# A change to a kernel

A Trainium2 kernel in Tile. Each change is traced through the code before it is run; then its result is given, and at the end why.

## The inputs

From the reference program:

~~~python
kernel_name = 'mk_gps_d1_gnn_r16_6ddc1e'
~~~

The reference program's inputs, by name, type and shape:

~~~text
x: float32 [6250, 256]
src: int32 [100000]
dst: int32 [100000]
L0_gnn_W1: float32 [256, 256]
L0_gnn_b1: float32 [256]
L0_gnn_W2: float32 [256, 256]
L0_gnn_att_src: float32 [256]
L0_gnn_att_dst: float32 [256]
L0_gnn_b2: float32 [256]
L0_mix_w_qkv: float32 [1536, 256]
L0_mix_w_out: float32 [256, 512]
L0_mix_b_out: float32 [256]
L0_ffn_Wg: float32 [256, 8]
L0_ffn_bg: float32 [8]
L0_ffn_W1: float32 [8, 256, 512]
L0_ffn_b1: float32 [8, 512]
L0_ffn_W2: float32 [8, 512, 256]
L0_ffn_b2: float32 [8, 256]
~~~

## The kernel

This version passes the check below.

~~~python
from contextlib import ExitStack
import concourse.bass as bass
import concourse.tile as tile
from concourse import mybir
from concourse._compat import with_exitstack
from concourse.masks import make_identity
FP = mybir.dt.float32
BF = mybir.dt.bfloat16
I32 = mybir.dt.int32
U16 = mybir.dt.uint16
AF = mybir.ActivationFunctionType
ALU = mybir.AluOpType
AX = mybir.AxisListType
PSUM = bass.MemoryType.PSUM
DVE = mybir.EngineType.DVE
P = 128
BIG = 1.0e30
def row_broadcast(ap, n):
    return bass.AP(tensor=ap.tensor, offset=ap.offset, ap=[[0, P], [1, n]])
@with_exitstack
def graph_block(
    ctx: ExitStack,
    tc: tile.TileContext,
    x: bass.AP,
    src: bass.AP,
    dst: bass.AP,
    gnn_W1: bass.AP,
    gnn_b1: bass.AP,
    gnn_W2: bass.AP,
    att_src: bass.AP,
    att_dst: bass.AP,
    gnn_b2: bass.AP,
    w_qkv: bass.AP,
    w_out: bass.AP,
    b_out: bass.AP,
    Wg: bass.AP,
    bg: bass.AP,
    f_W1: bass.AP,
    f_b1: bass.AP,
    f_W2: bass.AP,
    f_b2: bass.AP,
    out: bass.AP,
):
    nc = tc.nc
    N, D = x.shape
    E = src.shape[0]
    NX, _, H = f_W1.shape
    HEADS, DH = 8, 64
    INNER = HEADS * DH
    EPS = 1e-5
    NB = (N + P - 1) // P
    FULL = N // P
    LAST = N - FULL * P
    EP = 125
    EC = E // EP
    assert EP * EC == E and D == 2 * P and INNER == 4 * P and H == 4 * P
    G = 8
    NT = -(-((E + NB * (P - 1)) // P) // G) * G
    NGRP = NT // G
    NS = 8
    HT = NT // 2
    assert HT <= 512 and NB <= P
    def rows(i):
        return P if i < FULL else LAST
    const = ctx.enter_context(tc.tile_pool(name="const", bufs=1))
    keep = ctx.enter_context(tc.tile_pool(name="keep", bufs=1))
    dram = ctx.enter_context(tc.tile_pool(name="dram", bufs=1, space=bass.MemoryType.DRAM))
    ident = const.tile([P, P], FP, name="ident")
    make_identity(nc, ident)
    iota_f = const.tile([P, P], FP, name="iota_f")
    nc.gpsimd.iota(iota_f, pattern=[[1, P]], base=0, channel_multiplier=0, allow_small_or_imprecise_dtypes=True)
    iota_v = const.tile([P, P], FP, name="iota_v")
    nc.gpsimd.iota(iota_v, pattern=[[1, P]], base=P, channel_multiplier=0, allow_small_or_imprecise_dtypes=True)
    pcol = const.tile([P, 1], FP, name="pcol")
    nc.gpsimd.iota(pcol, pattern=[[0, 1]], base=0, channel_multiplier=1, allow_small_or_imprecise_dtypes=True)
    ones = const.tile([P, P], FP, name="ones")
    nc.vector.memset(ones, 1.0)
    eps_t = const.tile([P, 1], FP, name="eps_t")
    nc.vector.memset(eps_t, EPS)
    b1_bc = const.tile([P, D], FP, name="b1_bc")
    nc.scalar.dma_start(b1_bc, row_broadcast(gnn_b1, D))
    b2_bc = const.tile([P, D], FP, name="b2_bc")
    nc.scalar.dma_start(b2_bc, row_broadcast(gnn_b2, D))
    xres = keep.tile([P, NB, D], FP, name="xres")
    RW = D + 2
    dinv = keep.tile([P, NB], FP, name="dinv")
    srcidx = keep.tile([P, NT], I32, name="srcidx")
    dlx = keep.tile([P, NT], FP, name="dlx")
    pen = keep.tile([P, NT], FP, name="pen")
    blk_i = keep.tile([1, NT], I32, name="blk_i")
    OHT = keep.tile([NB, NT], FP, name="OHT")
    w2x = keep.tile([P, 2, D + 2], FP, name="w2x")
    ytab = dram.tile([N, D], FP, name="ytab")
    gtab = dram.tile([N, RW], FP, name="gtab")
    slots = [dram.tile([P * NT, 1], I32, name=f"slots{k}") for k in range(NS)]
    with ExitStack() as s1:
        edge = s1.enter_context(tc.tile_pool(name="edge", bufs=1))
        e2 = s1.enter_context(tc.tile_pool(name="e2", bufs=2))
        dense = s1.enter_context(tc.tile_pool(name="dense", bufs=1))
        d2 = s1.enter_context(tc.tile_pool(name="d2", bufs=2))
        ps1 = s1.enter_context(tc.tile_pool(name="ps1", bufs=1, space=PSUM))
        dst_i = edge.tile([EP, EC], I32, name="dst_i")
        nc.sync.dma_start(dst_i, dst.rearrange("(p c) -> p c", c=EC))
        src_i = edge.tile([EP, EC], I32, name="src_i")
        nc.sync.dma_start(src_i, src.rearrange("(p c) -> p c", c=EC))
        XL = 12
        for i in range(0, FULL, XL):
            nc.sync.dma_start(
                xres[:, i : i + XL, :], x[i * P : (i + XL) * P, :].rearrange("(i p) d -> p i d", p=P)
            )
        nc.sync.dma_start(xres[:LAST, FULL, :], x[FULL * P :, :])
        w1 = dense.tile([P, 2, D], FP, name="w1")
        nc.scalar.dma_start(w1, gnn_W1.rearrange("(k p) d -> p k d", p=P))
        nc.scalar.dma_start(w2x[:, :, 0:D], gnn_W2.rearrange("(k p) d -> p k d", p=P))
        att = dense.tile([P, 2, 2], FP, name="att")
        nc.scalar.dma_start(att[:, :, 0:1], att_src.rearrange("(k p x) -> p k x", p=P, x=1))
        nc.scalar.dma_start(att[:, :, 1:2], att_dst.rearrange("(k p x) -> p k x", p=P, x=1))
        wq = dense.tile([P, 4, D], FP, name="wq")
        nc.scalar.dma_start(wq, w_qkv[0:INNER, :].rearrange("(j p) c -> p j c", p=P))
        wo = dense.tile([P, 2, INNER], FP, name="wo")
        nc.scalar.dma_start(wo, w_out.rearrange("(o p) c -> p o c", p=P))
        bo = dense.tile([1, D], FP, name="bo")
        nc.scalar.dma_start(bo, b_out.rearrange("(x d) -> x d", x=1))
        merged = edge.tile([P, NT], I32, name="merged")
        nc.gpsimd.memset(merged, 0)
        for k in range(NS):
            nc.scalar.dma_start(slots[k].rearrange("(p t) x -> p (t x)", p=P), merged)
        blk_f = edge.tile([EP, EC], FP, name="blk_f")
        dl_i = edge.tile([EP, EC], I32, name="dl_i")
        dl_f = edge.tile([EP, EC], FP, name="dl_f")
        nc.vector.tensor_single_scalar(dl_i, dst_i, P - 1, op=ALU.bitwise_and)
        nc.vector.tensor_copy(dl_f, dl_i)
        nc.vector.tensor_single_scalar(dst_i, dst_i, 7, op=ALU.logical_shift_right)
        nc.vector.tensor_copy(blk_f, dst_i)
        pk = src_i
        nc.vector.tensor_scalar(pk, src_i, 8, P, op0=ALU.logical_shift_left, op1=ALU.bitwise_or)
        nc.vector.tensor_tensor(pk, pk, dl_i, op=ALU.bitwise_or)
        onesE = edge.tile([EP, EC], FP, name="onesE")
        nc.gpsimd.memset(onesE, 1.0)
        pos = edge.tile([EP, EC], FP, name="pos")
        nc.vector.memset(pos, 0.0)
        cnt = edge.tile([EP, NB], FP, name="cnt")
        for b in range(NB):
            oh = e2.tile([EP, EC], BF, name="oh")
            nc.vector.tensor_scalar(oh, blk_f, float(b), None, op0=ALU.is_equal)
            run = e2.tile([EP, EC], FP, name="run")
            nc.vector.tensor_tensor_scan(run, onesE, oh, 0.0, op0=ALU.mult, op1=ALU.add)
            nc.vector.copy_predicated(pos, oh.bitcast(U16), run)
            nc.scalar.copy(cnt[:, b : b + 1], run[:, EC - 1 : EC])
        upper = edge.tile([EP, EP], FP, name="upper")
        nc.vector.tensor_scalar(upper, iota_f[:EP, :EP], pcol[:EP], None, op0=ALU.is_gt)
        before = ps1.tile([EP, NB], FP, name="small")
        nc.tensor.matmul(before, upper, cnt, start=True, stop=True)
        base = edge.tile([EP, NB], FP, name="base")
        nc.vector.tensor_copy(base, before)
        total = ps1.tile([P, NB], FP, name="small")
        nc.tensor.matmul(total, ones[:EP, :], cnt, start=True, stop=True)
        nt_i = edge.tile([P, NB], I32, name="nt_i")
        nc.vector.tensor_scalar(nt_i, total, float(P - 1), None, op0=ALU.add)
        nc.vector.tensor_single_scalar(nt_i, nt_i, 7, op=ALU.logical_shift_right)
        bounds = edge.tile([P, 2, NB], FP, name="bounds")
        nt_f = edge.tile([P, NB], FP, name="nt_f")
        nc.vector.tensor_copy(nt_f, nt_i)
        nc.vector.tensor_tensor_scan(bounds[:, 1, :], ones[:, :NB], nt_f, 0.0, op0=ALU.mult, op1=ALU.add)
        nc.vector.tensor_sub(bounds[:, 0, :], bounds[:, 1, :], nt_f)
        nc.vector.scalar_tensor_tensor(
            base, bounds[:EP, 0, :], float(P), base, op0=ALU.mult, op1=ALU.add
        )
        nc.vector.tensor_scalar(base, base, -1.0, None, op0=ALU.add)
        for b in range(NB):
            oh = e2.tile([EP, EC], BF, name="oh")
            nc.vector.tensor_scalar(oh, blk_f, float(b), None, op0=ALU.is_equal)
            nc.vector.scalar_tensor_tensor(pos, oh, base[:, b : b + 1], pos, op0=ALU.mult, op1=ALU.add)
        pos_i = dst_i
        addr = edge.tile([EP, EC], I32, name="addr")
        nc.vector.tensor_copy(pos_i, pos)
        nc.vector.tensor_single_scalar(dl_i, pos_i, P - 1, op=ALU.bitwise_and)
        nc.vector.tensor_single_scalar(pos_i, pos_i, 7, op=ALU.logical_shift_right)
        nc.vector.scalar_tensor_tensor(addr, dl_i, float(NT), pos_i, op0=ALU.mult, op1=ALU.add)
        for c in range(EC):
            nc.gpsimd.indirect_dma_start(
                out=slots[c % NS][:, :],
                out_offset=bass.IndirectOffsetOnAxis(ap=addr[:, c : c + 1], axis=0),
                in_=pk[:, c : c + 1],
                in_offset=None,
            )
        nc.vector.memset(bounds[:, 1, NB - 1 : NB], 1.0e9)
        bcol = edge.tile([NB, 2], FP, name="bcol")
        for j in range(2):
            pt = ps1.tile([P, P], FP, name="small")
            nc.tensor.transpose(pt[:NB, :], bounds[:, j, :], ident)
            nc.vector.tensor_copy(bcol[:, j : j + 1], pt[:NB, 0:1])
        blk_t = edge.tile([P, NT], FP, name="blk_t")
        iota_t = blk_t[:NB, :]
        nc.gpsimd.iota(iota_t, pattern=[[1, NT]], base=0, channel_multiplier=0, allow_small_or_imprecise_dtypes=True)
        nc.vector.tensor_scalar(OHT, iota_t, bcol[:, 0:1], None, op0=ALU.is_ge)
        nc.vector.scalar_tensor_tensor(OHT, iota_t, bcol[:, 1:2], OHT, op0=ALU.is_lt, op1=ALU.mult)
        bval = edge.tile([NB, P], FP, name="bval")
        nc.vector.tensor_scalar(bval, ones[:NB, :], pcol[:NB], None, op0=ALU.mult)
        for h in range(2):
            pb = ps1.tile([P, HT], FP, name="small")
            nc.tensor.matmul(pb, bval, OHT[:, h * HT : (h + 1) * HT], start=True, stop=True)
            nc.vector.tensor_copy(blk_t[:, h * HT : (h + 1) * HT], pb)
        nc.vector.tensor_copy(blk_i, blk_t[0:1, :])
        nc.vector.memset(pen[:, 0:1], -BIG)
        nc.vector.tensor_tensor(pen[:, 1:], blk_t[:, 1:], blk_t[:, : NT - 1], op=ALU.not_equal)
        nc.vector.tensor_scalar(pen[:, 1:], pen[:, 1:], -BIG, None, op0=ALU.mult)
        iota_b = edge.tile([P, P], BF, name="iota_b")
        nc.vector.tensor_copy(iota_b, iota_f)
        deg = ps1.tile([P, NB], FP, name="deg")
        KD = 8
        for c0 in range(0, EC, KD):
            ohd = e2.tile([EP, KD, P], BF, name="ohd")
            ohb = e2.tile([EP, KD, NB], BF, name="ohb")
            nc.vector.tensor_tensor(
                ohb, iota_f[:EP, None, :NB].to_broadcast([EP, KD, NB]),
                blk_f[:, c0 : c0 + KD, None].to_broadcast([EP, KD, NB]), op=ALU.is_equal,
            )
            for k in range(KD):
                c = c0 + k
                nc.vector.tensor_scalar(ohd[:, k, :], iota_b[:EP], dl_f[:, c : c + 1], None, op0=ALU.is_equal)
                nc.tensor.matmul(deg, ohd[:, k, :], ohb[:, k, :], start=(c == 0), stop=(c == EC - 1))
        sdeg = edge.tile([P, NB], FP, name="sdeg")
        nc.scalar.activation(sdeg, deg, AF.Sqrt, bias=ones[:, 0:1], scale=1.0)
        nc.vector.reciprocal(dinv, sdeg)
        mv = dense.tile([P, NB, 2], FP, name="mv")
        nc.vector.memset(mv[:, NB - 1, :], 1.0)
        rstd = dense.tile([P, NB], FP, name="rstd")
        for i in range(NB):
            n = rows(i)
            st = d2.tile([P, 6], FP, name="st")
            nc.vector.bn_stats(st[:n], xres[:n, i, :])
            nc.vector.bn_aggr(mv[:n, i, :], st[:n])
        nc.scalar.activation(rstd, mv[:, :, 1], AF.Sqrt, bias=eps_t, scale=1.0)
        nc.vector.reciprocal(rstd, rstd)
        wkvT = dense.tile([P, 2, 2 * INNER], FP, name="wkvT")
        for j in range(8):
            wr = d2.tile([P, D], FP, name="wr")
            nc.scalar.dma_start(wr, w_qkv[INNER + j * P : INNER + (j + 1) * P, :])
            pt = ps1.tile([P, 2, P], FP, name="tp", bufs=2)
            for k in range(2):
                nc.tensor.transpose(pt[:, k, :], wr[:, k * P : (k + 1) * P], ident)
            nc.scalar.copy(wkvT[:, :, j * P : (j + 1) * P], pt)
        wmean = dense.tile([P, 2, 2 * HEADS], FP, name="wmean")
        for k in range(2):
            wk3 = wkvT[:, k, :].rearrange("p (h d) -> p h d", d=DH)
            nc.vector.tensor_reduce(wmean[:, k, :], wk3, AX.X, ALU.add)
            nc.vector.tensor_scalar(wmean[:, k, :], wmean[:, k, :], 1.0 / DH, None, op0=ALU.mult)
            nc.vector.tensor_tensor(
                wk3, wk3, wmean[:, k, :, None].to_broadcast([P, 2 * HEADS, DH]), op=ALU.subtract
            )
        woT = dense.tile([P, 4, D], FP, name="woT")
        for j in range(4):
            pt = ps1.tile([P, 2, P], FP, name="tp", bufs=2)
            for o in range(2):
                nc.tensor.transpose(pt[:, o, :], wo[:, o, j * P : (j + 1) * P], ident)
            nc.scalar.copy(woT[:, j, :], pt.rearrange("p o c -> p (o c)"))
        w2T = dense.tile([P, 2, D], FP, name="w2T")
        for o in range(2):
            pt = ps1.tile([P, 2, P], FP, name="tp", bufs=2)
            for k in range(2):
                nc.tensor.transpose(pt[:, k, :], w2x[:, k, o * P : (o + 1) * P], ident)
            nc.scalar.copy(w2T[:, o, :], pt.rearrange("p k c -> p (k c)"))
        for k in range(2):
            pa = ps1.tile([P, 2], FP, name="small")
            for o in range(2):
                nc.tensor.matmul(pa, w2T[:, o, k * P : (k + 1) * P], att[:, o, :], start=(o == 0), stop=(o == 1))
            nc.scalar.copy(w2x[:, k, D : D + 2], pa)
        def normed_T(i):
            n = rows(i)
            xn = d2.tile([P, D], FP, name="xn")
            nc.vector.tensor_scalar(
                xn[:n], xres[:n, i, :], mv[:n, i, 0:1], rstd[:n, i : i + 1], op0=ALU.subtract, op1=ALU.mult
            )
            pt = ps1.tile([P, 2, P], FP, name="tp", bufs=2)
            for k in range(2):
                nc.tensor.transpose(pt[:, k, :n], xn[:n, k * P : (k + 1) * P], ident[:n, :n])
            xnT = d2.tile([P, 2, P], FP, name="xnT")
            nc.scalar.copy(xnT[:, :, :n], pt[:, :, :n])
            return xnT
        dots = ps1.tile([P, 4, P], FP, name="dots")
        for i in range(NB):
            n = rows(i)
            xnT = normed_T(i)
            pw = ps1.tile([P, D], FP, name="xw")
            for k in range(2):
                nc.tensor.matmul(pw[:n], xnT[:, k, :n], w1[:, k, :], start=(k == 0), stop=(k == 1))
            y = d2.tile([P, D], FP, name="y")
            nc.vector.tensor_scalar(y[:n], pw[:n], dinv[:n, i : i + 1], None, op0=ALU.mult)
            nc.sync.dma_start(ytab[i * P : i * P + n, :], y[:n])
            kv = ps1.tile([P, 2, INNER], FP, name="kv")
            for k in range(2):
                for s in range(2):
                    nc.tensor.matmul(
                        kv[:n, s, :], xnT[:, k, :n], wkvT[:, k, s * INNER : (s + 1) * INNER],
                        start=(k == 0), stop=(k == 1),
                    )
            sq = d2.tile([P, 2, INNER], FP, name="sq")
            nc.scalar.activation(sq[:n], kv[:n], AF.Square)
            var = d2.tile([P, 2, HEADS], FP, name="var")
            nc.vector.tensor_reduce(
                var[:n].rearrange("p s h -> p (s h)"),
                sq[:n].rearrange("p s (h d) -> p (s h) d", d=DH), AX.X, ALU.add,
            )
            nc.vector.tensor_scalar(var[:n], var[:n], 1.0 / DH, EPS, op0=ALU.mult, op1=ALU.add)
            rr = d2.tile([P, HEADS], FP, name="rr")
            nc.vector.tensor_tensor(rr[:n], var[:n, 0, :], var[:n, 1, :], op=ALU.mult)
            nc.scalar.activation(rr[:n], rr[:n], AF.Sqrt)
            nc.vector.reciprocal(rr[:n], rr[:n])
            kk = d2.tile([P, INNER], FP, name="kk")
            nc.scalar.copy(kk[:n], kv[:n, 0, :])
            vv = d2.tile([P, INNER], FP, name="vv")
            nc.vector.tensor_tensor(
                vv[:n].rearrange("p (h d) -> p h d", d=DH),
                kv[:n, 1, :].rearrange("p (h d) -> p h d", d=DH),
                rr[:n, :, None].to_broadcast([n, HEADS, DH]), op=ALU.mult,
            )
            for j in range(4):
                nc.tensor.matmul(
                    dots[:, j, :], vv[:n, j * P : (j + 1) * P], kk[:n, j * P : (j + 1) * P],
                    start=(i == 0 and j == 0), stop=(i == NB - 1), skip_group_check=True,
                )
        dT = dense.tile([P, 4, P], FP, name="dT")
        nc.gpsimd.memset(dT, 0.0)
        for s in range(2):
            h = slice(s * DH, (s + 1) * DH)
            nc.vector.tensor_scalar(dT[h, :, h], dots[h, :, h], 1.0 / N, None, op0=ALU.mult)
        bp = dense.tile([P, 4, D], FP, name="bp")
        for j in range(4):
            pw = ps1.tile([P, D], FP, name="xw")
            nc.tensor.matmul(pw, dT[:, j, :], woT[:, j, :], start=True, stop=True)
            nc.scalar.copy(bp[:, j, :], pw)
        wm = dense.tile([P, 2, D], FP, name="wm")
        for k in range(2):
            pw = ps1.tile([P, D], FP, name="xw")
            for j in range(4):
                nc.tensor.matmul(pw, wq[:, j, k * P : (k + 1) * P], bp[:, j, :], start=(j == 0), stop=(j == 3))
            nc.scalar.copy(wm[:, k, :], pw)
        for i in range(NB):
            n = rows(i)
            xnT = normed_T(i)
            pw = ps1.tile([P, D], FP, name="xw")
            for k in range(2):
                nc.tensor.matmul(pw[:n], xnT[:, k, :n], wm[:, k, :], start=(k == 0), stop=False)
            nc.tensor.matmul(pw[:n], ones[0:1, :n], bo, start=False, stop=True)
            nc.vector.tensor_tensor(xres[:n, i, :], pw[:n], xres[:n, i, :], op=ALU.add)
        for k in range(NS):
            part = e2.tile([P, NT], I32, name="part")
            tc.keep_in_program_order(nc.sync.dma_start(part, slots[k].rearrange("(p t) x -> p (t x)", p=P)))
            if k == 0:
                tc.keep_in_program_order(nc.vector.tensor_copy(merged, part))
            else:
                tc.keep_in_program_order(nc.vector.tensor_tensor(merged, merged, part, op=ALU.bitwise_or))
        nc.vector.tensor_single_scalar(srcidx, merged, 8, op=ALU.logical_shift_right)
        nc.vector.tensor_single_scalar(merged, merged, 255, op=ALU.bitwise_and)
        nc.vector.tensor_copy(dlx, merged)
    def block_registers(g):
        _, v = nc.values_load_multi_w_load_instructions(
            blk_i[0:1, g * G : (g + 1) * G], engines=(DVE,), min_val=0, max_val=NB - 1,
            skip_runtime_bounds_check_because="each tile's block is a sum over a one-hot of NB blocks",
        )
        return v
    small = ctx.enter_context(tc.tile_pool(name="small", bufs=1))
    accp = tc.alloc_tile_pool(name="accp", bufs=1, side="right")
    acc = accp.tile([P, NB, RW], FP, name="acc")
    nc.vector.memset(acc[:, NB - 1, :], 0.0)
    nc.vector.memset(acc[:, :, 0:1], 1.0)
    nc.sync.dma_start(acc[:, :FULL, 1 : D + 1], ytab[: FULL * P, :].rearrange("(i p) d -> p i d", p=P))
    nc.sync.dma_start(acc[:LAST, FULL, 1 : D + 1], ytab[FULL * P :, :])
    with ExitStack() as s2:
        rp = s2.enter_context(tc.tile_pool(name="rp", bufs=3))
        sp = s2.enter_context(tc.tile_pool(name="sp", bufs=2))
        ps2 = s2.enter_context(tc.tile_pool(name="ps2", bufs=1, space=PSUM))
        for g in range(NGRP):
            R = rp.tile([P, G, D], FP, name="R")
            S = sp.tile([P, G, P], FP, name="S")
            blk = block_registers(g)
            for k in range(G):
                t = g * G + k
                nc.gpsimd.indirect_dma_start(
                    out=R[:, k, :], out_offset=None, in_=ytab[:, :],
                    in_offset=bass.IndirectOffsetOnAxis(ap=srcidx[:, t : t + 1], axis=0),
                )
            for k in range(G):
                t = g * G + k
                nc.vector.tensor_scalar(S[:, k, :], iota_v, dlx[:, t : t + 1], None, op0=ALU.is_equal)
                pa = ps2.tile([P, D], FP, name="agg", bufs=4)
                nc.tensor.matmul(pa, S[:, k, :], R[:, k, :], start=True, stop=True)
                a = acc[:, bass.ds(blk[k], 1), 1 : D + 1].rearrange("p x d -> p (x d)")
                nc.vector.tensor_tensor(a, pa, a, op=ALU.add)
        asad = sp.tile([P, 2, NB], FP, name="asad", bufs=1)
        nc.vector.memset(asad, 0.0)
        for i in range(NB):
            n = rows(i)
            h = sp.tile([P, D], FP, name="h")
            nc.vector.scalar_tensor_tensor(
                h, acc[:, i, 1 : D + 1], dinv[:, i : i + 1], b1_bc, op0=ALU.mult, op1=ALU.add
            )
            pt = ps2.tile([P, 2, P], FP, name="tp", bufs=2)
            for k in range(2):
                nc.tensor.transpose(pt[:, k, :], h[:, k * P : (k + 1) * P], ident)
            hT = sp.tile([P, 2, P], FP, name="hT")
            nc.scalar.activation(hT, pt, AF.Relu)
            pw = ps2.tile([P, D + 2], FP, name="pw", bufs=2)
            for k in range(2):
                nc.tensor.matmul(pw[:n], hT[:, k, :n], w2x[:, k, :], start=(k == 0), stop=(k == 1))
            nc.scalar.copy(acc[:n, i, 1:RW], pw[:n, 0 : D + 1])
            nc.vector.tensor_copy(asad[:n, :, i], pw[:n, D : D + 2])
            nc.sync.dma_start(gtab[i * P : i * P + n, :], acc[:n, i, :])
        lift = small.tile([P, 2, NT], FP, name="lift")
        for j in range(2):
            pt = ps2.tile([P, P], FP, name="tp", bufs=2)
            nc.tensor.transpose(pt[:NB, :], asad[:, j, :], ident)
            aT = sp.tile([NB, P], FP, name="aT")
            nc.vector.tensor_copy(aT, pt[:NB, :])
            for h in range(2):
                pl = ps2.tile([P, HT], FP, name="pw", bufs=2)
                nc.tensor.matmul(pl, aT, OHT[:, h * HT : (h + 1) * HT], start=True, stop=True)
                nc.scalar.copy(lift[:, j, h * HT : (h + 1) * HT], pl)
        low = sp.tile([P, 1], FP, name="low")
        nc.vector.tensor_reduce(low, asad[:, 0, :], AX.X, ALU.min)
        pt = ps2.tile([P, P], FP, name="tp", bufs=2)
        nc.tensor.transpose(pt[0:1, :], low, ident)
        low1 = sp.tile([1, 1], FP, name="low1")
        nc.vector.tensor_reduce(low1, pt[0:1, :], AX.X, ALU.min)
        nc.vector.tensor_scalar(low1, low1, -1.0, None, op0=ALU.add)
        pl = ps2.tile([P, 1], FP, name="pw", bufs=2)
        nc.tensor.matmul(pl, ones[0:1, :], low1, start=True, stop=True)
        lowb = small.tile([P, 1], FP, name="lowb")
        nc.vector.tensor_copy(lowb, pl)
    with ExitStack() as s3:
        rp = s3.enter_context(tc.tile_pool(name="rp3", bufs=3))
        sp = s3.enter_context(tc.tile_pool(name="sp3", bufs=2))
        ps3 = s3.enter_context(tc.tile_pool(name="ps3", bufs=1, space=PSUM))
        prevA = None
        for g in range(NGRP):
            ts = slice(g * G, (g + 1) * G)
            R = rp.tile([P, G, RW], FP, name="R")
            blk = block_registers(g)
            for k in range(G):
                t = g * G + k
                nc.gpsimd.indirect_dma_start(
                    out=R[:, k, :], out_offset=None, in_=gtab[:, :],
                    in_offset=bass.IndirectOffsetOnAxis(ap=srcidx[:, t : t + 1], axis=0),
                )
            ae = R[:, :, D + 1]
            asp = sp.tile([P, G], FP, name="asp")
            nc.vector.tensor_scalar(asp, ae, lowb, None, op0=ALU.subtract)
            W = sp.tile([P, G, P], FP, name="W")
            ST = sp.tile([P, G, P], FP, name="ST")
            mt = sp.tile([P, G], FP, name="mt")
            for h in range(0, G, 4):
                pt = ps3.tile([P, 4, P], FP, name="tp", bufs=2)
                for k in range(h, h + 4):
                    t = g * G + k
                    nc.vector.tensor_scalar(
                        W[:, k, :], iota_v, dlx[:, t : t + 1], asp[:, k : k + 1], op0=ALU.is_equal, op1=ALU.mult
                    )
                    nc.tensor.transpose(pt[:, k - h, :], W[:, k, :], ident)
                nc.vector.tensor_reduce(mt[:, h : h + 4], pt, AX.X, ALU.max)
                nc.scalar.activation(ST[:, h : h + 4, :], pt, AF.Sign)
            AM = sp.tile([P, 2, G], FP, name="AM")
            nc.vector.scalar_tensor_tensor(
                mt, mt, lowb, lift[:, 0, ts], op0=ALU.add, op1=ALU.max
            )
            nc.vector.tensor_tensor_scan(
                AM[:, 0, :], pen[:, ts], mt, 0.0 if prevA is None else prevA[:, 0, G - 1 : G],
                op0=ALU.add, op1=ALU.max,
            )
            if prevA is None:
                nc.vector.tensor_copy(AM[:, 1, 0:1], pen[:, 0:1])
            else:
                nc.vector.tensor_tensor(
                    AM[:, 1, 0:1], prevA[:, 0, G - 1 : G], pen[:, g * G : g * G + 1], op=ALU.add
                )
            nc.vector.tensor_tensor(
                AM[:, 1, 1:G], AM[:, 0, 0 : G - 1], pen[:, g * G + 1 : (g + 1) * G], op=ALU.add
            )
            nc.vector.tensor_tensor(AM[:, 1, :], AM[:, 1, :], lift[:, 0, ts], op=ALU.max)
            prevA = AM
            M = sp.tile([P, 2, G], FP, name="M")
            nc.vector.tensor_tensor(
                M, AM, lift[:, 1, None, ts].to_broadcast([P, 2, G]), op=ALU.add
            )
            nc.vector.scalar_tensor_tensor(M, M, 0.2, M, op0=ALU.mult, op1=ALU.max)
            corr = sp.tile([P, G], FP, name="corr")
            nc.vector.tensor_tensor(corr, M[:, 1, :], M[:, 0, :], op=ALU.subtract)
            nc.scalar.activation(corr, corr, AF.Exp)
            dm = sp.tile([P, G, 2], FP, name="dm")
            nc.vector.tensor_copy(dm[:, :, 0], lift[:, 1, ts])
            nc.vector.tensor_copy(dm[:, :, 1], M[:, 0, :])
            pe = ps3.tile([P, G, 2], FP, name="pe", bufs=2)
            for k in range(G):
                nc.tensor.matmul(pe[:, k, :], ST[:, k, :], dm[:, k, :], start=True, stop=True)
            z = sp.tile([P, G], FP, name="z")
            nc.vector.tensor_tensor(z, pe[:, :, 0], ae, op=ALU.add)
            nc.vector.scalar_tensor_tensor(z, z, 0.2, z, op0=ALU.mult, op1=ALU.max)
            nc.vector.tensor_tensor(z, z, pe[:, :, 1], op=ALU.subtract)
            nc.vector.tensor_scalar(z, z, 30.0, None, op0=ALU.min)
            nc.scalar.activation(z, z, AF.Exp)
            PW = sp.tile([P, G, P], FP, name="PW")
            for k in range(G):
                t = g * G + k
                nc.vector.tensor_scalar(
                    PW[:, k, :], iota_v, dlx[:, t : t + 1], z[:, k : k + 1], op0=ALU.is_equal, op1=ALU.mult
                )
                pa = ps3.tile([P, D + 1], FP, name="agg", bufs=4)
                nc.tensor.matmul(pa, PW[:, k, :], R[:, k, 0 : D + 1], start=True, stop=True)
                a = acc[:, bass.ds(blk[k], 1), 0 : D + 1].rearrange("p x d -> p (x d)")
                nc.vector.scalar_tensor_tensor(a, a, corr[:, k : k + 1], pa, op0=ALU.mult, op1=ALU.add)
    with ExitStack() as s4:
        wp = s4.enter_context(tc.tile_pool(name="wp", bufs=1))
        ps4 = s4.enter_context(tc.tile_pool(name="ps4", bufs=1, space=PSUM))
        HC = H // P
        fw1 = wp.tile([P, 2, NX, H], FP, name="fw1")
        fw2 = wp.tile([P, HC, NX, D], FP, name="fw2")
        for e in range(NX):
            nc.sync.dma_start(fw1[:, :, e, :], f_W1[e].rearrange("(k p) h -> p k h", p=P))
            nc.scalar.dma_start(fw2[:, :, e, :], f_W2[e].rearrange("(c p) d -> p c d", p=P))
        wgs = wp.tile([P, 2, NX], FP, name="wgs")
        nc.sync.dma_start(wgs, Wg.rearrange("(k p) e -> p k e", p=P))
        bg_bc = wp.tile([P, NX], FP, name="bg_bc")
        nc.sync.dma_start(bg_bc, row_broadcast(bg, NX))
        fb2 = wp.tile([NX, D], FP, name="fb2")
        nc.sync.dma_start(fb2, f_b2)
        b1r = wp.tile([NX * HC, P], FP, name="b1r")
        nc.sync.dma_start(b1r, f_b1.rearrange("e (c p) -> (e c) p", p=P))
        b1T = wp.tile([P, NX * HC], FP, name="b1T")
        pt = ps4.tile([P, 2, P], FP, name="tp")
        nc.tensor.transpose(pt[:, 0, : NX * HC], b1r, ident[: NX * HC, : NX * HC])
        nc.scalar.copy(b1T, pt[:, 0, : NX * HC])
        rs = wp.tile([P, NB], FP, name="rs")
        nc.vector.tensor_scalar(rs, acc[:, :, 0], 1e-16, None, op0=ALU.add)
        nc.vector.reciprocal(rs, rs)
        mv2 = wp.tile([P, NB, 2], FP, name="mv2")
        nc.vector.memset(mv2[:, NB - 1, :], 1.0)
        rstd2 = wp.tile([P, NB], FP, name="rstd2")
        with tc.tile_pool(name="xp", bufs=2) as xp:
            for i in range(NB):
                n = rows(i)
                h = xp.tile([P, D], FP, name="h")
                nc.vector.scalar_tensor_tensor(
                    h, acc[:, i, 1 : D + 1], rs[:, i : i + 1], b2_bc, op0=ALU.mult, op1=ALU.add
                )
                nc.vector.scalar_tensor_tensor(
                    xres[:n, i, :], h[:n], 0.0, xres[:n, i, :], op0=ALU.max, op1=ALU.add
                )
                st = xp.tile([P, 6], FP, name="st")
                nc.vector.bn_stats(st[:n], xres[:n, i, :])
                nc.vector.bn_aggr(mv2[:n, i, :], st[:n])
        accp.release()
        fp = s4.enter_context(tc.tile_pool(name="fp", bufs=2))
        nc.scalar.activation(rstd2, mv2[:, :, 1], AF.Sqrt, bias=eps_t, scale=1.0)
        nc.vector.reciprocal(rstd2, rstd2)
        iota8 = iota_f[:, None, 0:NX].to_broadcast([P, 4, NX])
        iota88 = wp.tile([P, 4, NX], FP, name="iota88")
        nc.vector.tensor_scalar(iota88, iota8, float(NX), None, op0=ALU.add)
        def first_max(gs, oh):
            m1 = fp.tile([P, 4], FP, name="m1")
            nc.vector.tensor_reduce(m1, gs, AX.X, ALU.max)
            eq = fp.tile([P, 4, NX], FP, name="eq")
            nc.vector.tensor_tensor(eq, gs, m1[:, :, None].to_broadcast([P, 4, NX]), op=ALU.is_equal)
            nc.vector.scalar_tensor_tensor(eq, eq, -float(NX), iota88, op0=ALU.mult, op1=ALU.add)
            nc.vector.tensor_reduce(m1, eq, AX.X, ALU.min)
            nc.vector.tensor_tensor(oh, iota8, m1[:, :, None].to_broadcast([P, 4, NX]), op=ALU.is_equal)
        for i0 in range(0, NB, 4):
            tiles = range(i0, min(i0 + 4, NB))
            wd = sum(rows(i) for i in tiles)
            x2T = fp.tile([P, 2, 4 * P], FP, name="x2T")
            pg = ps4.tile([P, 4, NX], FP, name="pg")
            gs = fp.tile([P, 4, NX], FP, name="gs")
            nc.gpsimd.memset(gs, 0.0)
            for i in tiles:
                n, j = rows(i), i - i0
                xn = fp.tile([P, D], FP, name="xn")
                nc.vector.tensor_scalar(
                    xn[:n], xres[:n, i, :], mv2[:n, i, 0:1], rstd2[:n, i : i + 1], op0=ALU.subtract, op1=ALU.mult
                )
                pt = ps4.tile([P, 2, P], FP, name="tp")
                for k in range(2):
                    nc.tensor.transpose(pt[:, k, :n], xn[:n, k * P : (k + 1) * P], ident[:n, :n])
                nc.vector.tensor_copy(x2T[:, :, j * P : j * P + n], pt[:, :, :n])
                for k in range(2):
                    nc.tensor.matmul(
                        pg[:n, j, :], x2T[:, k, j * P : j * P + n], wgs[:, k, :], start=(k == 0), stop=(k == 1)
                    )
                nc.vector.tensor_tensor(gs[:n, j, :], pg[:n, j, :], bg_bc[:n], op=ALU.add)
            oh1 = fp.tile([P, 4, NX], FP, name="oh1")
            first_max(gs, oh1)
            nc.vector.scalar_tensor_tensor(gs, oh1, -BIG, gs, op0=ALU.mult, op1=ALU.add)
            oh2 = fp.tile([P, 4, NX], FP, name="oh2")
            first_max(gs, oh2)
            nc.vector.tensor_tensor(oh1, oh1, oh2, op=ALU.add)
            ob = fp.tile([P, 4, D], FP, name="ob")
            for i in tiles:
                n, j = rows(i), i - i0
                pt = ps4.tile([P, 2, P], FP, name="tp")
                nc.tensor.transpose(pt[:NX, 0, :n], oh1[:n, j, :], ident[:n, :n])
                mT = fp.tile([NX, P], FP, name="mT")
                nc.vector.tensor_copy(mT[:, :n], pt[:NX, 0, :n])
                py = ps4.tile([P, D], FP, name="py", bufs=3)
                nc.tensor.matmul(py[:n], mT[:, :n], fb2, start=True, stop=True)
                nc.vector.tensor_tensor(ob[:n, j, :], py[:n], xres[:n, i, :], op=ALU.add)
            for e in range(NX):
                hT = fp.tile([P, HC, 4 * P], FP, name="hT")
                for c in range(HC):
                    ph = ps4.tile([P, 4 * P], FP, name="ph", bufs=3)
                    for k in range(2):
                        nc.tensor.matmul(
                            ph[:, :wd], fw1[:, k, e, c * P : (c + 1) * P], x2T[:, k, :wd],
                            start=(k == 0), stop=(k == 1),
                        )
                    nc.scalar.activation(
                        hT[:, c, :wd], ph[:, :wd], AF.Gelu, bias=b1T[:, e * HC + c : e * HC + c + 1], scale=1.0
                    )
                for i in tiles:
                    n, j = rows(i), i - i0
                    py = ps4.tile([P, D], FP, name="py", bufs=3)
                    for c in range(HC):
                        nc.tensor.matmul(
                            py[:n], hT[:, c, j * P : j * P + n], fw2[:, c, e, :], start=(c == 0), stop=(c == HC - 1)
                        )
                    nc.vector.scalar_tensor_tensor(
                        ob[:n, j, :], py[:n], oh1[:n, j, e : e + 1], ob[:n, j, :], op0=ALU.mult, op1=ALU.add
                    )
            if i0 + 4 <= FULL:
                nc.sync.dma_start(
                    out[i0 * P : (i0 + 4) * P, :].rearrange("(i p) d -> p i d", p=P), ob
                )
            else:
                for i in tiles:
                    n, j = rows(i), i - i0
                    nc.sync.dma_start(out[i * P : i * P + n, :], ob[:n, j, :])
_INS = [
    "x", "src", "dst", "L0_gnn_W1", "L0_gnn_b1", "L0_gnn_W2", "L0_gnn_att_src", "L0_gnn_att_dst", "L0_gnn_b2",
    "L0_mix_w_qkv", "L0_mix_w_out", "L0_mix_b_out", "L0_ffn_Wg", "L0_ffn_bg", "L0_ffn_W1", "L0_ffn_b1",
    "L0_ffn_W2", "L0_ffn_b2",
]
_OUTS = [((6250, 256), "float32")]
def kernel(**inputs):
    import numpy as _np
    import concourse.bacc as _bacc
    import concourse.tile as _tile
    from concourse import mybir as _mybir
    from concourse.bass_utils import run_bass_kernel_spmd as _run
    nc = _bacc.Bacc("TRN2", target_bir_lowering=False, num_devices=1)
    arrays, args = {}, []
    for name in _INS:
        a = _np.ascontiguousarray(inputs[name])
        arrays[f"in_{name}_dram"] = a
        args.append(nc.dram_tensor(f"in_{name}_dram", a.shape, _mybir.dt.from_np(a.dtype), kind="ExternalInput").ap())
    for i, (shape, dtype) in enumerate(_OUTS):
        dt = _mybir.dt.from_np(_np.dtype(dtype))
        args.append(nc.dram_tensor(f"out_{i}_dram", shape, dt, kind="ExternalOutput").ap())
    with _tile.TileContext(nc) as tc:
        graph_block(tc, *args)
    r = _run(nc, [arrays], core_ids=[0])
    got = tuple(r.results[0][f"out_{i}_dram"] for i in range(len(_OUTS)))
    return got[0]
~~~

## The check

Each version is built for the chip and then run in the instruction-level simulator with its race detector on. The run must end, and the outputs must be finite and agree with the reference within bounds. A version can fail by a data race, a semaphore race, a deadlock, NaN or inf, wrong values, a read of memory that it has not written, or a refusal by the build. The simulator fills memory that was never written with NaN and refuses most reads of bytes that still belong to an earlier tile. Tile gives a tile its slot at its first write; tiles of one tag take their slots in the order in which the code first writes them, while other ready work may be reordered; a deadlock over slots is found when the kernel is built.

## Change 1, to the kernel above

~~~diff
--- before.py
+++ after.py
@@ -13,6 +13,8 @@
 AX = mybir.AxisListType
 PSUM = bass.MemoryType.PSUM
 DVE = mybir.EngineType.DVE
+ACT = mybir.EngineType.Activation
+SP = mybir.EngineType.SP
 P = 128
 BIG = 1.0e30
 def row_broadcast(ap, n):
@@ -60,6 +62,9 @@
     NS = 8
     HT = NT // 2
     assert HT <= 512 and NB <= P
+    PAIR = 2 * P
+    NPAIR = (2 * N + NX * (PAIR - 1)) // PAIR
+    NSLOT = NPAIR * PAIR
     def rows(i):
         return P if i < FULL else LAST
     const = ctx.enter_context(tc.tile_pool(name="const", bufs=1))
@@ -92,6 +97,7 @@
     w2x = keep.tile([P, 2, D + 2], FP, name="w2x")
     ytab = dram.tile([N, D], FP, name="ytab")
     gtab = dram.tile([N, RW], FP, name="gtab")
+    xs = dram.tile([NSLOT, D], FP, name="xs")
     slots = [dram.tile([P * NT, 1], I32, name=f"slots{k}") for k in range(NS)]
     with ExitStack() as s1:
         edge = s1.enter_context(tc.tile_pool(name="edge", bufs=1))
@@ -109,6 +115,12 @@
                 xres[:, i : i + XL, :], x[i * P : (i + XL) * P, :].rearrange("(i p) d -> p i d", p=P)
             )
         nc.sync.dma_start(xres[:LAST, FULL, :], x[FULL * P :, :])
+        nothing = dense.tile([P, 4 * D], FP, name="nothing")
+        nc.gpsimd.memset(nothing, 0.0)
+        nc.sync.dma_start(
+            xs.rearrange("(p a r) d -> p a (r d)", p=P, r=4),
+            nothing[:, None, :].to_broadcast([P, NSLOT // (4 * P), 4 * D]),
+        )
         w1 = dense.tile([P, 2, D], FP, name="w1")
         nc.scalar.dma_start(w1, gnn_W1.rearrange("(k p) d -> p k d", p=P))
         nc.scalar.dma_start(w2x[:, :, 0:D], gnn_W2.rearrange("(k p) d -> p k d", p=P))
@@ -512,11 +524,6 @@
         wp = s4.enter_context(tc.tile_pool(name="wp", bufs=1))
         ps4 = s4.enter_context(tc.tile_pool(name="ps4", bufs=1, space=PSUM))
         HC = H // P
-        fw1 = wp.tile([P, 2, NX, H], FP, name="fw1")
-        fw2 = wp.tile([P, HC, NX, D], FP, name="fw2")
-        for e in range(NX):
-            nc.sync.dma_start(fw1[:, :, e, :], f_W1[e].rearrange("(k p) h -> p k h", p=P))
-            nc.scalar.dma_start(fw2[:, :, e, :], f_W2[e].rearrange("(c p) d -> p c d", p=P))
         wgs = wp.tile([P, 2, NX], FP, name="wgs")
         nc.sync.dma_start(wgs, Wg.rearrange("(k p) e -> p k e", p=P))
         bg_bc = wp.tile([P, NX], FP, name="bg_bc")
@@ -525,10 +532,10 @@
         nc.sync.dma_start(fb2, f_b2)
         b1r = wp.tile([NX * HC, P], FP, name="b1r")
         nc.sync.dma_start(b1r, f_b1.rearrange("e (c p) -> (e c) p", p=P))
-        b1T = wp.tile([P, NX * HC], FP, name="b1T")
+        b1T = wp.tile([P, HC, NX], FP, name="b1T")
         pt = ps4.tile([P, 2, P], FP, name="tp")
         nc.tensor.transpose(pt[:, 0, : NX * HC], b1r, ident[: NX * HC, : NX * HC])
-        nc.scalar.copy(b1T, pt[:, 0, : NX * HC])
+        nc.scalar.copy(b1T, pt[:, 0, : NX * HC].rearrange("p (e c) -> p c e", c=HC))
         rs = wp.tile([P, NB], FP, name="rs")
         nc.vector.tensor_scalar(rs, acc[:, :, 0], 1e-16, None, op0=ALU.add)
         nc.vector.reciprocal(rs, rs)
@@ -552,85 +559,164 @@
         fp = s4.enter_context(tc.tile_pool(name="fp", bufs=2))
         nc.scalar.activation(rstd2, mv2[:, :, 1], AF.Sqrt, bias=eps_t, scale=1.0)
         nc.vector.reciprocal(rstd2, rstd2)
-        iota8 = iota_f[:, None, 0:NX].to_broadcast([P, 4, NX])
-        iota88 = wp.tile([P, 4, NX], FP, name="iota88")
+        ys = dram.tile([NSLOT, D], FP, name="ys")
+        NG = NB * NX
+        gp = s4.enter_context(tc.tile_pool(name="gp", bufs=1))
+        gs = gp.tile([P, NB, NX], FP, name="gs")
+        nc.vector.memset(gs[:, NB - 1, :], 0.0)
+        def normed(i):
+            n = rows(i)
+            xn = fp.tile([P, D], FP, name="xn", bufs=4)
+            nc.vector.tensor_scalar(
+                xn[:n], xres[:n, i, :], mv2[:n, i, 0:1], rstd2[:n, i : i + 1], op0=ALU.subtract, op1=ALU.mult
+            )
+            return xn
+        for i in range(NB):
+            n = rows(i)
+            xn = normed(i)
+            pt = ps4.tile([P, 2, P], FP, name="tp")
+            for k in range(2):
+                nc.tensor.transpose(pt[:, k, :n], xn[:n, k * P : (k + 1) * P], ident[:n, :n])
+            x2T = fp.tile([P, 2, P], FP, name="x2T")
+            nc.scalar.copy(x2T[:, :, :n], pt[:, :, :n])
+            pg = ps4.tile([P, NX], FP, name="pg")
+            for k in range(2):
+                nc.tensor.matmul(pg[:n], x2T[:, k, :n], wgs[:, k, :], start=(k == 0), stop=(k == 1))
+            nc.vector.tensor_tensor(gs[:n, i, :], pg[:n], bg_bc[:n], op=ALU.add)
+        iota8 = iota_f[:, None, 0:NX].to_broadcast([P, NB, NX])
+        iota88 = gp.tile([P, NB, NX], FP, name="iota88")
         nc.vector.tensor_scalar(iota88, iota8, float(NX), None, op0=ALU.add)
-        def first_max(gs, oh):
-            m1 = fp.tile([P, 4], FP, name="m1")
+        m1 = gp.tile([P, NB], FP, name="m1")
+        eq = gp.tile([P, NB, NX], FP, name="eq")
+        def first_max(oh):
             nc.vector.tensor_reduce(m1, gs, AX.X, ALU.max)
-            eq = fp.tile([P, 4, NX], FP, name="eq")
-            nc.vector.tensor_tensor(eq, gs, m1[:, :, None].to_broadcast([P, 4, NX]), op=ALU.is_equal)
+            nc.vector.tensor_tensor(eq, gs, m1[:, :, None].to_broadcast([P, NB, NX]), op=ALU.is_equal)
             nc.vector.scalar_tensor_tensor(eq, eq, -float(NX), iota88, op0=ALU.mult, op1=ALU.add)
             nc.vector.tensor_reduce(m1, eq, AX.X, ALU.min)
-            nc.vector.tensor_tensor(oh, iota8, m1[:, :, None].to_broadcast([P, 4, NX]), op=ALU.is_equal)
-        for i0 in range(0, NB, 4):
-            tiles = range(i0, min(i0 + 4, NB))
-            wd = sum(rows(i) for i in tiles)
-            x2T = fp.tile([P, 2, 4 * P], FP, name="x2T")
-            pg = ps4.tile([P, 4, NX], FP, name="pg")
-            gs = fp.tile([P, 4, NX], FP, name="gs")
-            nc.gpsimd.memset(gs, 0.0)
-            for i in tiles:
-                n, j = rows(i), i - i0
-                xn = fp.tile([P, D], FP, name="xn")
-                nc.vector.tensor_scalar(
-                    xn[:n], xres[:n, i, :], mv2[:n, i, 0:1], rstd2[:n, i : i + 1], op0=ALU.subtract, op1=ALU.mult
-                )
+            nc.vector.tensor_tensor(oh, iota8, m1[:, :, None].to_broadcast([P, NB, NX]), op=ALU.is_equal)
+        oh1 = gp.tile([P, NB, NX], FP, name="oh1")
+        oh2 = gp.tile([P, NB, NX], FP, name="oh2")
+        mask = gp.tile([P, NB, NX], FP, name="mask")
+        first_max(oh1)
+        nc.vector.scalar_tensor_tensor(gs, oh1, -BIG, gs, op0=ALU.mult, op1=ALU.add)
+        first_max(oh2)
+        nc.vector.tensor_tensor(mask, oh1, oh2, op=ALU.add)
+        valid = gp.tile([P, 1], FP, name="valid")
+        nc.vector.tensor_single_scalar(valid, pcol, float(LAST), op=ALU.is_lt)
+        nc.vector.tensor_scalar(mask[:, NB - 1, :], mask[:, NB - 1, :], valid, None, op0=ALU.mult)
+        upper4 = gp.tile([P, P], FP, name="upper4")
+        nc.vector.tensor_scalar(upper4, iota_f, pcol, None, op0=ALU.is_gt)
+        mflat = mask.rearrange("p i e -> p (i e)")
+        before4 = ps4.tile([P, NB, NX], FP, name="py", bufs=3)
+        nc.tensor.matmul(before4.rearrange("p i e -> p (i e)"), upper4, mflat, start=True, stop=True)
+        total4 = ps4.tile([P, NB, NX], FP, name="py", bufs=3)
+        nc.tensor.matmul(total4.rearrange("p i e -> p (i e)"), ones, mflat, start=True, stop=True)
+        tot = gp.tile([P, NX, NB], FP, name="tot")
+        nc.vector.tensor_copy(tot, total4.rearrange("p i e -> p e i"))
+        go = gp.tile([P, NX, NB], FP, name="go")
+        nc.vector.memset(go, 1.0)
+        nc.vector.memset(go[:, :, 0:1], 0.0)
+        cum = gp.tile([P, NX, NB], FP, name="cum")
+        nc.vector.tensor_tensor_scan(
+            cum.rearrange("p e i -> p (e i)"), go.rearrange("p e i -> p (e i)"), tot.rearrange("p e i -> p (e i)"),
+            0.0, op0=ALU.mult, op1=ALU.add,
+        )
+        np_i = gp.tile([P, NX], I32, name="np_i")
+        nc.vector.tensor_scalar(np_i, cum[:, :, NB - 1], float(PAIR - 1), None, op0=ALU.add)
+        nc.vector.tensor_single_scalar(np_i, np_i, 8, op=ALU.logical_shift_right)
+        np_f = gp.tile([P, NX], FP, name="np_f")
+        nc.vector.tensor_copy(np_f, np_i)
+        pend = gp.tile([P, NX], FP, name="pend")
+        nc.vector.tensor_tensor_scan(pend, ones[:, :NX], np_f, 0.0, op0=ALU.mult, op1=ALU.add)
+        pbase = gp.tile([P, NX], FP, name="pbase")
+        nc.vector.tensor_sub(pbase, pend, np_f)
+        nc.vector.tensor_sub(cum, cum, tot)
+        nc.vector.scalar_tensor_tensor(
+            cum, pbase[:, :, None].to_broadcast([P, NX, NB]), float(PAIR), cum, op0=ALU.mult, op1=ALU.add
+        )
+        slot = gp.tile([P, NB, NX], FP, name="slot")
+        nc.vector.tensor_tensor(slot, before4, cum.rearrange("p e i -> p i e"), op=ALU.add)
+        slot_i = []
+        for s, oh in enumerate((oh1, oh2)):
+            nc.vector.tensor_tensor(eq, oh, slot, op=ALU.mult)
+            nc.vector.tensor_reduce(m1, eq, AX.X, ALU.add)
+            si = gp.tile([P, NB], I32, name=f"slot{s}")
+            nc.vector.tensor_copy(si, m1)
+            slot_i.append(si)
+        pe_f = gp.tile([1, NPAIR, NX], FP, name="pe_f")
+        nc.vector.tensor_tensor(
+            pe_f, iota_f[0:1, 0:NPAIR, None].to_broadcast([1, NPAIR, NX]),
+            pend[0:1, None, :].to_broadcast([1, NPAIR, NX]), op=ALU.is_ge,
+        )
+        pe_s = gp.tile([1, NPAIR], FP, name="pe_s")
+        nc.vector.tensor_reduce(pe_s, pe_f, AX.X, ALU.add)
+        pe_i = gp.tile([1, NPAIR], I32, name="pe_i")
+        nc.vector.tensor_scalar(pe_i, pe_s, float(NX - 1), None, op0=ALU.min)
+        for i in range(NB):
+            n = rows(i)
+            xn = normed(i)
+            for s in range(2):
+                put = nc.gpsimd.indirect_dma_start(
+                    out=xs[:, :], out_offset=bass.IndirectOffsetOnAxis(ap=slot_i[s][:n, i : i + 1], axis=0),
+                    in_=xn[:n, :], in_offset=None,
+                )
+                tc.declare_no_dep(put.ins, group="put", reason="slots are distinct")
+                tc.add_to_no_dep_group("put", put.ins)
+        for i in range(NB):
+            n = rows(i)
+            pt = ps4.tile([P, 2, P], FP, name="tp")
+            nc.tensor.transpose(pt[:NX, 0, :n], mask[:n, i, :], ident[:n, :n])
+            mT = fp.tile([NX, P], FP, name="mT")
+            nc.scalar.copy(mT[:, :n], pt[:NX, 0, :n])
+            py = ps4.tile([P, D], FP, name="py", bufs=3)
+            nc.tensor.matmul(py[:n], mT[:, :n], fb2, start=True, stop=True)
+            nc.vector.tensor_tensor(xres[:n, i, :], py[:n], xres[:n, i, :], op=ALU.add)
+        for q in range(NPAIR):
+            _, (e,) = nc.values_load_multi_w_load_instructions(
+                pe_i[0:1, q : q + 1], engines=(SP, ACT), min_val=0, max_val=NX - 1,
+                skip_runtime_bounds_check_because="each pair's expert is clamped to the last",
+            )
+            w1q = fp.tile([P, 2, H], FP, name="w1q", bufs=3)
+            nc.sync.dma_start(w1q, f_W1[bass.ds(e, 1)].rearrange("x (k p) h -> p (x k) h", p=P))
+            w2q = fp.tile([P, HC, D], FP, name="w2q", bufs=3)
+            nc.sync.dma_start(w2q, f_W2[bass.ds(e, 1)].rearrange("x (c p) d -> p (x c) d", p=P))
+            xg = fp.tile([P, 2, D], FP, name="xg", bufs=3)
+            nc.sync.dma_start(xg, xs[q * PAIR : (q + 1) * PAIR, :].rearrange("(j p) d -> p j d", p=P))
+            xT = fp.tile([P, 2, PAIR], FP, name="xT")
+            for j in range(2):
                 pt = ps4.tile([P, 2, P], FP, name="tp")
                 for k in range(2):
-                    nc.tensor.transpose(pt[:, k, :n], xn[:n, k * P : (k + 1) * P], ident[:n, :n])
-                nc.vector.tensor_copy(x2T[:, :, j * P : j * P + n], pt[:, :, :n])
+                    nc.tensor.transpose(pt[:, k, :], xg[:, j, k * P : (k + 1) * P], ident)
+                nc.vector.tensor_copy(xT[:, :, j * P : (j + 1) * P], pt)
+            hT = fp.tile([P, HC, PAIR], FP, name="hT")
+            for c in range(HC):
+                ph = ps4.tile([P, PAIR], FP, name="ph", bufs=3)
                 for k in range(2):
                     nc.tensor.matmul(
-                        pg[:n, j, :], x2T[:, k, j * P : j * P + n], wgs[:, k, :], start=(k == 0), stop=(k == 1)
+                        ph, w1q[:, k, c * P : (c + 1) * P], xT[:, k, :], start=(k == 0), stop=(k == 1)
                     )
-                nc.vector.tensor_tensor(gs[:n, j, :], pg[:n, j, :], bg_bc[:n], op=ALU.add)
-            oh1 = fp.tile([P, 4, NX], FP, name="oh1")
-            first_max(gs, oh1)
-            nc.vector.scalar_tensor_tensor(gs, oh1, -BIG, gs, op0=ALU.mult, op1=ALU.add)
-            oh2 = fp.tile([P, 4, NX], FP, name="oh2")
-            first_max(gs, oh2)
-            nc.vector.tensor_tensor(oh1, oh1, oh2, op=ALU.add)
-            ob = fp.tile([P, 4, D], FP, name="ob")
-            for i in tiles:
-                n, j = rows(i), i - i0
-                pt = ps4.tile([P, 2, P], FP, name="tp")
-                nc.tensor.transpose(pt[:NX, 0, :n], oh1[:n, j, :], ident[:n, :n])
-                mT = fp.tile([NX, P], FP, name="mT")
-                nc.vector.tensor_copy(mT[:, :n], pt[:NX, 0, :n])
+                nc.scalar.activation(
+                    hT[:, c, :], ph, AF.Gelu, bias=b1T[:, c, bass.ds(e, 1)], scale=1.0
+                )
+            yb = fp.tile([P, 2, D], FP, name="yb")
+            for j in range(2):
                 py = ps4.tile([P, D], FP, name="py", bufs=3)
-                nc.tensor.matmul(py[:n], mT[:, :n], fb2, start=True, stop=True)
-                nc.vector.tensor_tensor(ob[:n, j, :], py[:n], xres[:n, i, :], op=ALU.add)
-            for e in range(NX):
-                hT = fp.tile([P, HC, 4 * P], FP, name="hT")
                 for c in range(HC):
-                    ph = ps4.tile([P, 4 * P], FP, name="ph", bufs=3)
-                    for k in range(2):
-                        nc.tensor.matmul(
-                            ph[:, :wd], fw1[:, k, e, c * P : (c + 1) * P], x2T[:, k, :wd],
-                            start=(k == 0), stop=(k == 1),
-                        )
-                    nc.scalar.activation(
-                        hT[:, c, :wd], ph[:, :wd], AF.Gelu, bias=b1T[:, e * HC + c : e * HC + c + 1], scale=1.0
+                    nc.tensor.matmul(
+                        py, hT[:, c, j * P : (j + 1) * P], w2q[:, c, :], start=(c == 0), stop=(c == HC - 1)
                     )
-                for i in tiles:
-                    n, j = rows(i), i - i0
-                    py = ps4.tile([P, D], FP, name="py", bufs=3)
-                    for c in range(HC):
-                        nc.tensor.matmul(
-                            py[:n], hT[:, c, j * P : j * P + n], fw2[:, c, e, :], start=(c == 0), stop=(c == HC - 1)
-                        )
-                    nc.vector.scalar_tensor_tensor(
-                        ob[:n, j, :], py[:n], oh1[:n, j, e : e + 1], ob[:n, j, :], op0=ALU.mult, op1=ALU.add
-                    )
-            if i0 + 4 <= FULL:
-                nc.sync.dma_start(
-                    out[i0 * P : (i0 + 4) * P, :].rearrange("(i p) d -> p i d", p=P), ob
-                )
-            else:
-                for i in tiles:
-                    n, j = rows(i), i - i0
-                    nc.sync.dma_start(out[i * P : i * P + n, :], ob[:n, j, :])
+                nc.vector.tensor_copy(yb[:, j, :], py)
+            nc.sync.dma_start(ys[q * PAIR : (q + 1) * PAIR, :].rearrange("(j p) d -> p j d", p=P), yb)
+        for i in range(NB):
+            n = rows(i)
+            for s in range(2):
+                yg = fp.tile([P, D], FP, name=f"yg{s}", bufs=3)
+                nc.gpsimd.indirect_dma_start(
+                    out=yg[:n, :], out_offset=None, in_=ys[:, :],
+                    in_offset=bass.IndirectOffsetOnAxis(ap=slot_i[s][:n, i : i + 1], axis=0),
+                )
+                nc.vector.tensor_tensor(xres[:n, i, :], yg[:n], xres[:n, i, :], op=ALU.add)
+            nc.sync.dma_start(out[i * P : i * P + n, :], xres[:n, i, :])
 _INS = [
     "x", "src", "dst", "L0_gnn_W1", "L0_gnn_b1", "L0_gnn_W2", "L0_gnn_att_src", "L0_gnn_att_dst", "L0_gnn_b2",
     "L0_mix_w_qkv", "L0_mix_w_out", "L0_mix_b_out", "L0_ffn_Wg", "L0_ffn_bg", "L0_ffn_W1", "L0_ffn_b1",
~~~

### Trace

1. The diff in order.
- ACT and SP engine names, then `PAIR`, `NPAIR`, `NSLOT`.
- DRAM tile `xs` [NSLOT, D], and `nothing` [P, 1024] in `dense`, with one DMA zeroing `xs`.
- `fw1`/`fw2` and their loads go; `b1T` becomes [P, HC, NX].
- `ys`, pool `gp`, `gs` for all blocks, and the gate loop on PSUM tags `tp` and `pg`.
- Routing: `oh1`, `oh2`, `mask`, `before4`/`total4` (tag `py`), scan, `slot`, `slot_i`, `pe_i`.
- Scatter loop into `xs` with a no-dependency group; output bias added into `xres`.
- 56 pairs with register `e`; final gathers from `ys`.

2. Sizes. N = 6250 gives NB = 49, FULL = 48, LAST = 106; `iota88` and `fb2` use NX, taken as 8 for numbers (NX itself comes from `f_W1.shape`). NPAIR = (12500 + 8·255)//256 = 14540//256 = 56 and NSLOT = 14336. The sum over experts of ceil(n_e/256) is at most (12500 + 8·255)/256, floored to 56, so every row has a slot below 14336. The bound holds for other NX by the same formula, though the zeroing view needs NSLOT to divide by 512: 14336/512 = 28, and "(p a r) d" gives a = 28, matching `NSLOT // (4 * P)`.

3. Does any pair read unwritten `xs`? The zeroing DMA names all 128·28·4 = 14336 rows, each once, with a repeating source, which the Trainium skill permits for sources only. Padding slots are therefore zero, and transposes of them stay finite.

4. Are the prefix counts right? `upper4[p, j]` is j > p, so the matmul yields the count of earlier partitions. `total4` uses `ones`, so every partition holds block totals. `go` is 0 at i = 0 and 1 elsewhere, and the scan computes go·state + tot: at i = 0 the state restarts with tot, at i = 48 it is the expert total. np = (total + 255) >> 8. `cum - tot` makes it exclusive and adding `pbase`·256 gives the start. The order in code, np read before `tensor_sub(cum, cum, tot)`, is a write-after-read that Tile orders.

5. The last block: rows 106..127 of `gs[:, 48, :]` are set to 0 by the memset before rows 0..105 are overwritten. Their masks are then multiplied by `valid` = (p < 106), so they count nothing. Their `slot_i` entries are never used because every indirect call takes `:n`.

6. Top-two selection: equal gives idx + 8 − 8, others idx + 8; the min gives the first maximum. The second round subtracts 1e30 at the first choice. This is the removed `first_max` on a wider shape. No gate weight existed in the old accumulation `py * oh1 + ob`, so adding two unweighted expert outputs agrees.

7. Expert of a pair: `pe_f` is q >= pend[e], summed. A pair q in [pbase, pend) of expert e has exactly the e preceding ends at or below it, empty experts included. A trailing pair gets NX, clamped to NX − 1; its `ys` rows are finite and no slot points there.

8. `b1T`: `b1r` row is e·HC + c, the transpose puts that in columns, and "p (e c) -> p c e" stores [c, e]. Reading `b1T[:, c, bass.ds(e, 1)]` gives the [P, 1] bias. `e` is loaded for SP (weight DMAs) and ACT (activation), exactly the engines that use it. A register offset in a pointer bias is new here (the earlier dynamic slices were DVE tensor operands); the Trainium skill does not say it is disallowed.

9. Weight views: W1's x stride is 2·128·512 elements, twice the k stride, so "(x k)" merges; W2's is 4·128·256, four c steps. Both give [P, 2, 512] and [P, 4, 256], matching the matmul slices.

10. PSUM: `tp` 1, `pg` 1, `py` 3, `ph` 3 make 8 banks. `before4` is 49·8·4 = 1568 bytes, inside a bank. It and `total4` hold two `py` slots; `total4` is released after the copy to `tot`, `before4` after `slot`. None of those readers needs a later `py`, so no slot cycle. Each `ph` or `py` has only its own accumulation group open.

11. SBUF in the last stage: 64 KiB-class `fw1` and `fw2` leave, while `fp` grows to roughly 60 KiB and `gp` about 17 KiB over `keep` near 67.5 KiB. The total stays far from the 208 KiB usable. Stage one grows by 4 KiB only.

12. Is the scatter ordered? Each put writes `xs[:, :]`, and `declare_no_dep(... group="put")` waives ordering only among puts. Slots are distinct by step 4: different experts have disjoint ranges, and inside one the block start plus partition rank is unique. So the overlapping flights touch different 1 KiB rows. The zeroing DMA is not in the group, nor are the `xg` reads or the `xn` writers, so those edges remain. The open question is whether a read takes edges to all 98 puts or to the newest alone. The printed lines do not show the tracker dropping the earlier ones.

13. `xres`: both `normed` loops precede the bias addition and read the old values; Tile orders the later in-place writes after them. The final loop adds `yg0`, then `yg1`, then stores. Every gather names all of `ys`, so it follows all 56 stores.

14. Operand legality: `slot`, `gs`, bias and output additions take one PSUM input each. GpSimd touches only SBUF and DRAM. Zero-filled `xs` is fp32, so no DMA casts.

15. Weighing: the arithmetic and bounds close. The riskiest access is the unordered scatter read back through `xg`; distinct slots from `slot = before4 + cum`, and a group holding only the puts, close it as far as printed. Smaller doubt sits with the register-indexed bias. The forecast is that the version will pass, a data race being the main alternative.

Verdict before the run: it passes the check (chance of passing: 70 in 100).

### Result

The version passed the check.

## Why change 1 passed

A near version produced NaN or inf:

~~~text
NonfiniteError: xs_30124 has 46592 nan elements, 71.09375%
~~~

From that version to this one:

~~~diff
--- before.py
+++ after.py
@@ -98,4 +98,5 @@
     ytab = dram.tile([N, D], FP, name="ytab")
     gtab = dram.tile([N, RW], FP, name="gtab")
+    xs = dram.tile([NSLOT, D], FP, name="xs")
     slots = [dram.tile([P * NT, 1], I32, name=f"slots{k}") for k in range(NS)]
     with ExitStack() as s1:
@@ -115,4 +116,10 @@
             )
         nc.sync.dma_start(xres[:LAST, FULL, :], x[FULL * P :, :])
+        nothing = dense.tile([P, 4 * D], FP, name="nothing")
+        nc.gpsimd.memset(nothing, 0.0)
+        nc.sync.dma_start(
+            xs.rearrange("(p a r) d -> p a (r d)", p=P, r=4),
+            nothing[:, None, :].to_broadcast([P, NSLOT // (4 * P), 4 * D]),
+        )
         w1 = dense.tile([P, 2, D], FP, name="w1")
         nc.scalar.dma_start(w1, gnn_W1.rearrange("(k p) d -> p k d", p=P))
@@ -553,5 +560,4 @@
         nc.scalar.activation(rstd2, mv2[:, :, 1], AF.Sqrt, bias=eps_t, scale=1.0)
         nc.vector.reciprocal(rstd2, rstd2)
-        xs = dram.tile([NSLOT, D], FP, name="xs")
         ys = dram.tile([NSLOT, D], FP, name="ys")
         NG = NB * NX
~~~

The place where it could most easily break is the padding inside a pair. Each expert's rows are rounded up to whole 256-row pairs, so the puts leave some rows of `xs` unwritten, yet `xg` loads `xs[q * PAIR : (q + 1) * PAIR, :]` whole. The lines that keep it right are `nc.gpsimd.memset(nothing, 0.0)` and the DMA into `xs.rearrange("(p a r) d -> p a (r d)", p=P, r=4)`. That DMA covers every row, and the put group holds only the puts, so the zeros stay ordered before them.

The near version had the same tile `xs` but no zeroing. Its message fits one pair load: 46592 / 0.7109375 = 65536 = 256·256 elements. 46592 / 256 = 182 NaN rows, leaving 74 written rows. So the read was likely an `xg` load of a partly filled pair; the message names `xs_30124` but not the reading instruction.

The deciding rule comes from the check: memory never written is NaN, and NaN on the way fails. The padded `ys` rows are never gathered, because `slot_i` names only real rows. On a chip, stale padding would therefore likely stay within unused rows (not run).

The scatter holds because `slot` gives distinct rows: `before4` ranks inside a block, and `cum` separates blocks and experts.

The trace in hindsight. Step 3 decided it, naming the zeroing DMA that covers the padding; the near version's 182 NaN rows are that padding. A number that is off: step 11's "`gp` about 17 KiB". With NX = 8, ten [49, 8] tiles give 15680 bytes, and `pe_f`, `upper4` and the small tiles bring the sum to about 19150, or 18.7 KiB; the space check still closes.

Step 14 is wrong on one operand: the final output additions read `yg` and `xres`, both in SBUF, so they take no PSUM input; the limit of one PSUM input still holds. Step 2 took NX as 8, and step 11's `keep` figure depends on `E`; both follow from the printed input shapes. Step 12's group meaning and its open question on dependency edges rested on unseen builder behaviour; the race detector reported nothing on this version. Step 8's doubt is settled as far as the build and simulator go: the register-indexed bias was accepted.

To carry over. When tokens are scattered into padded per-expert slots and whole padded blocks are then loaded, check that something writes the padding rows before the load, and that this write stays ordered before scatters whose mutual ordering has been waived.
